# A change to a kernel

A Trainium2 kernel in raw Bass. Each change is traced through the code before it is run; then its result is given, and at the end why.

## The inputs

From the reference program:

~~~python
kernel_name = 'mk_decoder_postln_d2_seqx_r4_aec3b8'
~~~

The reference program's inputs, by name, type and shape:

~~~text
x: float32 [32, 128, 256]
ctx_1024: float32 [32, 128, 256]
mask_BxS2_bk0: bool [32, 128]
L0_attn_a_param: float32 [256]
L0_attn_w_in: float32 [8, 32, 32]
L0_attn_b_in: float32 [8, 32]
L0_attn_w_a: float32 [8, 32, 32]
L0_attn_b_a: float32 [8, 32]
L0_xattn_Wq: float32 [256, 256]
L0_xattn_Wk: float32 [256, 256]
L0_xattn_Wv: float32 [256, 256]
L0_ffn_wg: float32 [256, 8]
L0_ffn_w1: float32 [8, 256, 1024]
L0_ffn_b1: float32 [8, 1024]
L0_ffn_w2: float32 [8, 1024, 256]
L0_ffn_b2: float32 [8, 256]
L1_attn_wq: float32 [256, 2, 128]
L1_attn_wk: float32 [256, 2, 128]
L1_attn_wv: float32 [256, 2, 128]
L1_attn_wo: float32 [2, 128, 256]
L1_xattn_Wq: float32 [256, 256]
L1_xattn_bq: float32 [256]
L1_xattn_Wk: float32 [256, 256]
L1_xattn_bk: float32 [256]
L1_xattn_Wv: float32 [256, 256]
L1_xattn_bv: float32 [256]
L1_xattn_Wo: float32 [256, 256]
L1_xattn_bo: float32 [256]
L1_ffn_hasher_w: float32 [32, 256]
L1_ffn_keys: float32 [64, 32]
L1_ffn_values_down: float32 [64, 256, 32]
L1_ffn_values_up: float32 [64, 32, 256]
L1_ffn_scale: float32 [1]
~~~

## The kernel

This version passes the check below. Parts that the changes do not touch are left out, as marked.

~~~python
from contextlib import ExitStack
import numpy as np
import concourse.bass as bass
from concourse import mybir
F32 = mybir.dt.float32
BF16 = mybir.dt.bfloat16
F32R = mybir.dt.float32r
I32 = mybir.dt.int32
U8 = mybir.dt.uint8
ALU = mybir.AluOpType
ACT = mybir.ActivationFunctionType
AX = mybir.AxisListType.X
P = 128
B, S, D = 32, 128, 256
NC_ = D // P
UB = 2
T = UB * S
UNITS = B // UB
LN_EPS = 1e-5
# ... lines 20 to 29 left out
def constants():
# ... lines 31 to 38 left out
    inv = (f(1.0) / scale).astype(f)
# ... lines 40 to 73 left out
    at, parts, where = 0, [], {}
# ... lines 75 to 81 left out
        self.nc, self.start, self.tile, self.size, self.at = nc, start, tile, size, 0
    def reset(self, at=0):
        self.at = at
# ... lines 85 to 107 left out
        self.fixed = isinstance(i, int)
# ... lines 109 to 116 left out
    def back(self, k):
        return Unit(self.i, self.c - k, self.m)
    def at(self, k, count):
        u = self.back(k)
        return u if not u.fixed or 0 <= u.n < count else None
# ... lines 122 to 131 left out
def done(eng, sem, u, per=1):
    if u.fixed and u.n < 0:
        return
    eng.wait_ge(sem, (u.n + 1) * per)
def landed(eng, sems, u, per=1):
    if u.fixed and u.n < 0:
        return
    eng.wait_ge(sems[u.p], (u.div(2) + 1) * (16 * per))
def landed4(eng, sems, u, per=1):
    if u.fixed and u.n < 0:
        return
    eng.wait_ge(sems[u.c % 4], (u.div(4) + 1) * (16 * per))
def decoder(nc, a, where, out):
    ctx = ExitStack()
    with ctx:
        def sb(name, shape, dt=F32):
            return ctx.enter_context(nc.sbuf_tensor(name, shape, dt))
        in_use = []
        def sem(name):
            in_use.append(nc.alloc_semaphore(name))
            return in_use[-1]
        def sem2(name):
            return [sem(name + "_0"), sem(name + "_1")]
        psum = ctx.enter_context(nc.psum_tensor("psum", [P, 8, 512], F32))
        def bank(k):
            return psum[:, k, :]
# ... lines 158 to 160 left out
        cF_d = nc.dram_tensor("cF_d", [UNITS, P, NC_ * T], F32, kind="Internal").ap()
        x2_d = nc.dram_tensor("x2_d", [B, S, D], F32, kind="Internal").ap()
        x4_d = nc.dram_tensor("x4_d", [B, S, D], F32, kind="Internal").ap()
        x5_d = nc.dram_tensor("x5_d", [B, S, D], F32, kind="Internal").ap()
        kv_d = nc.dram_tensor("kv_d", [UNITS, P, 2, NC_ * T], F32, kind="Internal").ap()
        y_d = nc.dram_tensor("y_d", [SLOTS, D], F32, kind="Internal").ap()
        x_u, ctx_u, out_u = units(a["x"]), units(a["ctx_1024"]), units(out)
        x2_u, x4_u, x5_u = units(x2_d), units(x4_d), units(x5_d)
# ... lines 169 to 173 left out
        def table(name):
            at, n = where[name]
            return const[:, at:at + n]
# ... lines 177 to 182 left out
        w_route = sb("w_route", [P, NC_, E0])
# ... lines 184 to 207 left out
        wait_cell = sb("wait_cell", [1, 2])
        minus_half = sb("minus_half", [P, UB, 1])
        logits = sb("logits", [P, B, E0])
# ... lines 211 to 213 left out
        s_const, s_zero, s_diag, s_tables, s_weights = (sem("s_" + n) for n in ("const", "zero", "diag", "tables", "weights"))
# ... lines 215 to 218 left out
        loads, tables_in, weights_in = [], [(const[:, P:], a["constants"][:, P:])], []
        vec_src = [("L0_attn_a_param", 2), ("L0_attn_b_in", 2), ("L0_attn_b_a", 2),
                   ("L1_xattn_bq", 2), ("L1_xattn_bk", 2), ("L0_ffn_b1", E0 * HID0 // P)]
        at = 0
# ... lines 223 to 292 left out
        def setup_pool(pool):
# ... lines 294 to 297 left out
            for dst, src in tables_in:
                pool.dma_start(dst, src).then_inc(s_tables, 16)
            for dst, src in weights_in:
                pool.dma_start(dst, src).then_inc(s_weights, 16)
# ... lines 302 to 317 left out
        def setup_vector(dve):
            dve.wait_ge(s_const, 16 * N_EARLY)
            nc.vector.tensor_scalar(mask_f[:, :], mask_in[:, :], -BIG, None, ALU.mult).then_inc(s_maskf, 1)
# ... lines 321 to 323 left out
            nc.vector.tensor_scalar(hgate_b[:, :], vec[:, V_BIN:V_BIN + 4], 0.5, None, ALU.mult).then_inc(s_setup, 1)
# ... lines 325 to 332 left out
            nc.vector.tensor_scalar(pdecay[:, :], ndecay[:, :], 0.5, None, ALU.mult).then_inc(s_setup, 1)
            dve.wait_ge(s_setup, 4)
            nc.vector.tensor_scalar(ndecay[:, :], ndecay[:, :], -0.5, None, ALU.mult).then_inc(s_setup, 1)
            nc.vector.memset(mask_one[:, :], -BIG).then_inc(s_setup, 1)
            nc.vector.tensor_copy(ident_bf[:, :], ident).then_inc(s_setup, 1)
        def setup_tables(dve):
            dve.wait_ge(s_tables, 16)
            nc.vector.tensor_scalar(kb_par[:, 0, :], vec[:, V_BK:V_BK + 2], table("even_heads"), None,
                                    ALU.mult).then_inc(s_setup, 1)
            nc.vector.tensor_scalar(kb_par[:, 1, :], vec[:, V_BK:V_BK + 2], table("odd_heads"), None,
                                    ALU.mult).then_inc(s_setup, 1)
            nc.vector.tensor_copy(causal_bf[:, :], table("causal")).then_inc(s_setup, 1)
# ... lines 345 to 349 left out
        add("tensor", setup_tensor)
        add("vector", setup_vector)
        def ln_bn(dve, u, src, stats, sems):
            for b in range(UB):
# ... lines 354 to 360 stand in the diff
                ins = nc.vector.bn_aggr(stats[:, b, 6:8], stats[:, b, 0:6])
            ins.then_inc(s_st, 1)
        def ln_eps(dve, u, stats, sems):
            done(dve, sems[0], u, 2)
            nc.vector.tensor_scalar(stats[:, :, 9:10], stats[:, :, 7:8], LN_EPS, None, ALU.add).then_inc(sems[1], 1)
        def ln_stats(dve, u, src, stats, sems):
            ln_bn(dve, u, src, stats, sems)
            ln_moments(dve, u, stats, sems)
            ln_eps(dve, u, stats, sems)
        def ln_apply(dve, u, src, dst, stats, sems):
            s_st, s_ag, s_rs, s_out = sems
            done(dve, s_rs, u)
            for b in range(UB):
                ins = nc.vector.tensor_scalar(dst[:, b, :], src[:, b, :], stats[:, b, 6:7], stats[:, b, 8:9],
                                              ALU.subtract, ALU.mult)
            ins.then_inc(s_out, 1)
        def rstd(pool, u, stats, sems):
            s_st, s_ag, s_rs, s_out = sems
            done(pool, s_ag, u)
            nc.gpsimd.tensor_tensor(stats[:, :, 8:9], stats[:, :, 9:10], minus_half[:, :, :], ALU.pow).then_inc(s_rs, 1)
        def to_feature(dst, src):
            for c in range(NC_):
                for b in range(UB):
                    ins = nc.tensor.transpose(dst[:, c * T + b * S:c * T + (b + 1) * S],
                                              src[:, b, c * P:(c + 1) * P], ident)
            return ins
# ... lines 387 to 398 left out
        def chunks(ap):
            return ap.rearrange("p (c t) -> p c t", c=NC_)
# ... lines 401 to 404 left out
        def seqs(ap):
            return ap.rearrange("p (b d) -> p b d", b=UB)
        def low_part(dst, src, high):
            return nc.vector.tensor_tensor(dst, src, high.bitcast(F32), ALU.subtract)
        def matmul_split(dst, left, right, start, stop):
            for k, (a_, b_) in enumerate(((0, 0), (0, 1), (1, 0))):
                ins = nc.tensor.matmul(dst, left[a_], right[b_], start=start and k == 0, stop=stop and k == 2,
                                       skip_group_check=True)
            return ins
        pool_cell = sb("pool_cell", [1, 8])
        def carry(pool, k):
            nc.gpsimd.tensor_tensor(pool_cell[:, k:k + 1], pool_cell[:, 7:8], pool_cell[:, 7:8], ALU.add)
# ... lines 417 to 464 stand in the diff
                if t.fixed and t.n == UNITS:
                    m_weights(sp, Unit(0, 0))
                    m_weights(sp, Unit(0, 2))
                if t.fixed and t.n == UNITS + 1:
                    for k in range(2):
                        landed(sp, a_cst, Unit(0, 2 + k))
                    for k in range(4):
                        kv_load(sp, Unit(0, k, 4))
            pipelined(sp, UNITS, A_LAG, step)
        def a_tensor(pe):
            pe.wait_ge(s_vec, 1)
            pe.wait_ge(s_mask, 1)
            def project(dst, name, src, par=False):
                for m in range(NC_):
                    for c in range(NC_):
                        ws = w[name][:, c, m::2] if par else w[name][:, c, m * P:(m + 1) * P]
                        ins = nc.tensor.matmul(dst[:, m * T:(m + 1) * T], ws, src[:, c, :],
# ... lines 482 to 511 stand in the diff
                        for c in range(NC_):
# ... lines 513 to 565 stand in the diff
                    to_feature(bank(2), A["x"][:, u0.p]).then_inc(aT_x, 1)
                if t.fixed and t.n == UNITS + A_LAG - 2:
                    for read in (a_tha, a_thx, a_xF, a_cF):
                        pe.wait_ge(read, UNITS)
                    pe.wait_ge(s_late, 16 * N_LATE)
                    kv_project(pe, Unit(0, 0, 4))
            pipelined(pe, UNITS, A_LAG, step)
        def a_scalar(act):
# ... lines 574 to 580 stand in the diff
                    nc.scalar.activation(A["m"][:, u2.p], A["a"][:, u2.p], ACT.Square, scale=0.5).then_inc(a_sq, 1)
                    done(act, a_sq, u2)
                    nc.scalar.activation(A["m"][:, u2.p], A["m"][:, u2.p], ACT.Sqrt, bias=0.25,
                                         scale=-1.0).then_inc(a_rt, 1)
                if u1:
                    done(act, a_gate, u1)
                    for c in range(NC_):
                        ins = nc.scalar.activation(A["tha"][:, u1.p, c, :], bank(3)[:, c * T:(c + 1) * T], ACT.Tanh,
                                                   bias=hgate_b[:, 2 + c:3 + c], scale=0.5)
                    ins.then_inc(a_tha, 1)
                    done(act, a_g1, u1.back(2))
                    for c in range(NC_):
                        ins = nc.scalar.activation(A["thx"][:, u1.p, c, :], bank(2)[:, c * T:(c + 1) * T], ACT.Tanh,
                                                   bias=hgate_b[:, c:c + 1], scale=0.5)
                    ins.then_inc(a_thx, 1)
                    done(act, a_tha, u1)
                    done(act, a_r, u1.back(2))
                    done(act, a_sq, u1.back(2))
                    for c in range(NC_):
                        ins = nc.scalar.activation(A["a"][:, u1.p, c, :], A["tha"][:, u1.p, c, :], ACT.Exp,
                                                   bias=ndecay[:, c:c + 1], scale=ndecay[:, c:c + 1])
                    ins.then_inc(a_dec, 1)
                    done(act, a_u, u1.back(2))
                    for c in range(NC_):
                        ins = nc.scalar.activation(seq(A["inv"][:, u1.p, c, :])[:, :, 1:S],
# ... lines 606 to 633 stand in the diff
                    nc.scalar.activation(A["xF"][:, u0.p], chunks(bank(2)), ACT.Copy).then_inc(a_xF, 1)
            pipelined(act, UNITS, A_LAG, step)
        def a_vector(dve):
            def bc(name, n):
                return table(name)[:, None, :].broadcast_to([P, n, S])
            def xpos(src, cos, sin, t1, t2, s_t):
                q = src.rearrange("p (c b s) -> p c b s", c=NC_, b=UB)
                nc.vector.tensor_tensor(t1.rearrange("p c (b s) -> p (c b) s", b=UB),
                                        src.rearrange("p (n s) -> p n s", s=S), bc(cos, NC_ * UB),
                                        ALU.mult).then_inc(s_t, 1)
                turn = table(sin).rearrange("p (c s) -> p c s", c=NC_)[:, :, None, :]
# ... lines 645 to 654 stand in the diff
                    p = u2.p
                    flat = {n: A[n][:, p].rearrange("p c t -> p (c t)") for n in ("inv", "h")}
                    flat |= {n: A[n].rearrange("p c t -> p (c t)") for n in ("u", "r")}
                    done(dve, a_thx, u2)
                    done(dve, a_mg, u2.back(2))
                    nc.vector.scalar_tensor_tensor(A["g"][:, p], A["thx"][:, p], 1.0, A["xF"][:, p], ALU.add,
                                                   ALU.mult).then_inc(a_g1, 1)
                    done(dve, a_cap, u2)
                    nc.vector.tensor_tensor_scan(flat["u"], flat["inv"], table("cap"), 1.0, ALU.mult,
                                                 ALU.min).then_inc(a_u, 1)
                    done(dve, a_u, u2)
# ... lines 666 to 699 stand in the diff
                    nc.vector.tensor_scalar(A["a"][:, u1.p], A["a"][:, u1.p], 1.0 - A_EPS, None,
                                            ALU.min).then_inc(a_min, 1)
# ... lines 702 to 711 stand in the diff
            dve.wait_ge(a_init, 3)
# ... lines 713 to 721 stand in the diff
                    done(pool, a_rt, u2)
                    done(pool, a_g1, u2)
                    done(pool, a_r1, u2.back(2))
                    nc.gpsimd.tensor_tensor(A["h"][:, u2.p], A["m"][:, u2.p], A["g"][:, u2.p],
                                            ALU.mult).then_inc(a_mg, 1)
                    done(pool, a_mg, u2)
                    nc.gpsimd.tensor_tensor(A["h"][:, u2.p], A["h"][:, u2.p],
                                            table("scan_eps")[:, :, None].broadcast_to([P, NC_, T]),
                                            ALU.add).then_inc(a_xe, 1)
# ... lines 731 to 749 stand in the diff
        add("sync", a_sync)
        add("tensor", a_tensor)
        add("scalar", a_scalar)
# ... lines 753 to 774 left out
        KV["cF"] = arena_y.take([P, 4, NC_, T])
# ... lines 776 to 780 left out
        def r_vector(dve):
# ... lines 782 to 786 left out
            def over_e(ap, n=B):
                return ap[:, :, None].broadcast_to([P, n, E0])
# ... lines 789 to 795 left out
            dve.wait_ge(a_lg, UNITS)
            dve.wait_ge(aT_x2, UNITS)
# ... lines 798 to 829 left out
            for part in range(R_PARTS):
# ... lines 831 to 834 left out
                then(nc.vector.tensor_tensor(R["block_id"][:, at, :],
                                             flat["slot2"][:, at, None].broadcast_to([P, n, NB + 1]),
                                             table("block")[:, None, :].broadcast_to([P, n, NB + 1]), ALU.is_ge))
                first = (part * n) % B
                nc.vector.tensor_tensor(R["block_id"][:, at, :], R["block_id"][:, at, :],
                                        table("token")[:, first:first + n, None].broadcast_to([P, n, NB + 1]),
                                        ALU.mult).then_inc(r_oh, 1)
# ... lines 842 to 851 left out
        def r_ranks(pe):
            pe.wait_ge(r_v, RV_ONEHOT)
            oh = R["oh"].rearrange("p c b e -> p (c b e)")
            nc.tensor.matmul(bank(0), table("before"), oh, start=True, stop=True)
            nc.tensor.matmul(bank(1), table("ones"), oh, start=True, stop=True).then_inc(r_rank, 1)
# ... lines 857 to 867 left out
        def kv_load(sp, u):
            done(sp, kv_p, u.back(4))
            sp.dma_start(KV["cF"][:, u.c % 4].rearrange("p c t -> p (c t)"), cF_d[u.n]).then_inc(kv_in[u.c % 4], 16)
        def kv_project(pe, u):
            landed4(pe, kv_in, u)
            done(pe, kv_s, u.back(2), 2)
            project_features(bank(2 + 2 * u.p), "L1_xattn_Wk", KV["cF"][:, u.c % 4])
# ... lines 875 to 881 stand in the diff
                if n == 1:
                    r_ranks(pe)
                if n == 5:
# ... lines 885 to 890 left out
        def kv_scalar(act):
            def step(u):
                done(act, kv_p, u)
                landed4(act, kv_st, u.back(4))
                nc.scalar.activation(KV["kv"][:, u.c % 4, 0], bank(2 + 2 * u.p), ACT.Copy).then_inc(kv_s, 1)
                nc.scalar.activation(KV["kv"][:, u.c % 4, 1], bank(3 + 2 * u.p), ACT.Copy).then_inc(kv_s, 1)
            for n in range(KV_FIRST):
                step(Unit(0, n, 4))
        def r_sync(sp):
            sp.wait_ge(s_setup, N_SETUP)
            for k in range(2):
                sp.wait_ge(a_cst[k], 16 * per_parity)
            sp.wait_ge(a_lg, UNITS)
# ... lines 904 to 949 left out
        def m_gpsimd(pool):
            for k in range(2):
                pool.wait_ge(a_st[k], 16 * per_parity)
# ... lines 953 to 1014 left out
        def m_scalar(act):
            def step(t):
# ... lines 1017 to 1033 left out
                if u0:
                    done(act, m_T, u0)
                    done(act, m_hp, u0.back(2), HC)
                    for c in range(NC_):
                        nc.scalar.activation(M["xF"][:, u0.p, 0, c, :], bank(c), ACT.Copy).then_inc(m_xh, 1)
# ... lines 1039 to 1051 left out
        def m_vector(dve):
            def step(t):
# ... lines 1054 to 1072 left out
                if u0:
                    done(dve, m_hp, u0.back(2), HC)
                    for c in range(NC_):
                        dve.wait_ge(m_xh, u0.n * NC_ + (c + 1))
                        low_part(M["xF"][:, u0.p, 1, c, :], bank(c), M["xF"][:, u0.p, 0, c, :]).then_inc(m_xF, 1)
# ... lines 1078 to 1122 left out
        c_x3F, c_q2, c_k2, c_vs, c_ex, c_pTs, c_os = (
            sem("c_" + n) for n in ("x3F", "q2", "k2", "vs", "ex", "pTs", "os"))
        c_qt, c_qr, c_kt, c_kr, c_mx, c_sub, c_sum, c_p, c_r4 = (
            sem("c_" + n) for n in ("qt", "qr", "kt", "kr", "mx", "sub", "sum", "p", "r4"))
        ln3 = [sem("ln3_" + n) for n in ("st", "ag", "rs", "out")]
        ln4 = [sem("ln4_" + n) for n in ("st", "ag", "rs", "out")]
# ... lines 1129 to 1137 left out
        def kv_rest_load(sp, k):
            sp.dma_start(KV["cF_rest"][:, k].rearrange("p c t -> p (c t)"),
                         cF_d[KV_FIRST + k]).then_inc(kr_in[k], 16)
# ... lines 1141 to 1147 left out
        def kv_rest_scalar(act):
            for k in range(KV_REST):
                act.wait_ge(kr_p, k + 1)
                landed4(act, kr_st, Unit(0, k - 4, 4))
                for j in range(2):
                    nc.scalar.activation(KV["kv_rest"][:, k % 4, j], bank(4 + 2 * (k % 2) + j),
                                         ACT.Copy).then_inc(kr_s, 1)
                act.wait_ge(kr_s, 2 * (k + 1))
                act.dma_start(kv_d[KV_FIRST + k], KV["kv_rest"][:, k % 4]).then_inc(kr_st[k % 4], 16)
        def c_sync(sp):
            def step(t):
# ... lines 1159 to 1162 left out
                if u:
                    done(sp, c_mix, u.back(2), 2)
                    sp.dma_start(C["x2"][:, u.p], x2_u[u.n]).then_inc(c_in[u.p], 16)
# ... lines 1166 to 1169 left out
                if t.fixed and t.n == 0:
                    sp.dma_start(X["mask_u8"], a["mask"].rearrange("(a b) s -> a (b s)", a=1)
                                 .broadcast_to([P, B * S])).then_inc(x_mask_in, 16)
# ... lines 1173 to 1178 left out
        def ln_shift(dve, u, stats, sems):
            done(dve, sems[0], u, 2)
            done(dve, sems[2], u.back(1), 2)
            nc.vector.tensor_scalar(stats[:, :, 9:10], stats[:, :, 7:8], LN_EPS, None, ALU.add)
            nc.vector.tensor_scalar(stats[:, :, 10:11], stats[:, :, 6:7], -1.0, None, ALU.mult).then_inc(sems[1], 1)
        def root_and_shift(pool, u, stats, sems):
            done(pool, sems[1], u)
            done(pool, sems[3], u.back(1))
            nc.gpsimd.tensor_tensor(stats[:, :, 8:9], stats[:, :, 9:10], minus_half[:, :, :], ALU.pow).then_inc(sems[2], 1)
            pool.wait_ge(sems[2], u.n * 2 + 1)
            nc.gpsimd.tensor_tensor(stats[:, :, 11:12], stats[:, :, 10:11], stats[:, :, 8:9],
                                    ALU.mult).then_inc(sems[2], 1)
        def ln_result(act, u, src, dst, stats, sems):
            done(act, sems[2], u, 2)
# ... lines 1193 to 1195 left out
            ins.then_inc(sems[3], 1)
        def c_gpsimd(pool):
# ... lines 1198 to 1200 left out
            def step(t):
# ... lines 1202 to 1204 left out
                if u:
                    landed(pool, c_y, u.back(2), 4)
                    nc.gpsimd.tensor_copy(c_idx_t[:, u.p], slot_g[:, :, bass.ds(u.n * UB, UB)]).then_inc(c_idx, 1)
# ... lines 1208 to 1227 left out
        def c_tensor(pe):
            kv_rest_tensor(pe)
            def project(u, k, name, s_out, read):
                for r in read:
                    done(pe, r, u.back(1))
                for h in range(H1):
                    for c in range(NC_):
                        ins = nc.tensor.matmul(bank(k)[:, h * T:(h + 1) * T], w[name][:, c, h * P:(h + 1) * P],
                                               C["x3F"][:, c, :], start=(c == 0), stop=(c == NC_ - 1))
                ins.then_inc(s_out, 1)
            def step(t):
                u1, u2, u3 = (t.at(k, UNITS) for k in (2, 3, 4))
                if u1:
                    done(pe, c_x3, u1)
                    done(pe, c_x3F, u1.back(1))
                    to_feature(bank(0), C["x3"][:, u1.c % 4]).then_inc(c_x3T, 1)
# ... lines 1244 to 1301 left out
        def c_scalar(act):
            kv_rest_scalar(act)
            def step(t):
                u0, u1, u2, u3, u4 = (t.at(k, UNITS) for k in (1, 2, 3, 4, 5))
                if u1:
                    done(act, c_x3T, u1)
                    done(act, c_v, u1.back(1))
                    nc.scalar.activation(C["x3F"], chunks(bank(0)), ACT.Copy).then_inc(c_x3F, 1)
                if u3:
                    done(act, c_pT, u3)
                    done(act, c_o, u3.back(1))
                    nc.scalar.activation(C["pT"], heads(bank(5)), ACT.Copy).then_inc(c_pTs, 1)
# ... lines 1314 to 1316 left out
                if u1:
                    done(act, c_q, u1)
                    done(act, c_S, u1.back(2))
                    nc.scalar.activation(C["q"][64:P, u1.p], bank(1)[64:P, :].rearrange("p (h t) -> p h t", h=H1),
                                         ACT.Copy).then_inc(c_q2, 1)
                if u3:
                    done(act, c_o, u3)
                    done(act, c_wo, u3.back(1))
                    nc.scalar.activation(C["oF"], chunks(bank(6)), ACT.Copy).then_inc(c_os, 1)
# ... lines 1326 to 1336 left out
                if u1:
                    done(act, c_k, u1)
                    done(act, c_S, u1.back(1))
                    nc.scalar.activation(C["k"][64:P], bank(2)[64:P, :].rearrange("p (h t) -> p h t", h=H1),
                                         ACT.Copy).then_inc(c_k2, 1)
# ... lines 1342 to 1350 left out
                if u1:
                    done(act, c_v, u1)
                    done(act, c_o, u1.back(2))
                    nc.scalar.activation(C["v"][:, u1.p], seqs(bank(3)), ACT.Copy).then_inc(c_vs, 1)
# ... lines 1355 to 1359 left out
        def c_vector(dve):
            def rope_products(src, dst, t2, s_t):
# ... lines 1362 to 1367 left out
                nc.vector.tensor_tensor(t3[32:64], s3[0:32], tb("rope_sin", 0, 32), ALU.mult).then_inc(s_t, 1)
# ... lines 1369 to 1374 left out
            def step(t):
                u0, u1, u2, u4 = (t.at(k, UNITS) for k in (1, 2, 3, 5))
                if u4:
                    done(dve, c_wo, u4)
                    done(dve, c_x4, u4.back(1))
                    nc.vector.tensor_tensor(C["r4"], seqs(bank(7)), C["x3"][:, u4.c % 4], ALU.add).then_inc(c_r4, 1)
# ... lines 1381 to 1400 left out
                if u2:
# ... lines 1402 to 1405 left out
                    nc.vector.tensor_scalar(C["less"], C["mx"], 1.0 / P, None, ALU.mult).then_inc(c_sub, 1)
# ... lines 1407 to 1452 left out
        x_xF, x_qs, x_ks, x_ex, x_mT = (
            sem("x_" + n) for n in ("xF", "qs", "ks", "ex", "mT"))
        x_vs, x_mx, x_rec, x_at, x_r, x_xb, x_one = (
            sem("x_" + n) for n in ("vs", "mx", "rec", "at", "r", "xb", "one"))
        ln5 = [sem("ln5_" + n) for n in ("st", "ag", "rs", "out")]
# ... lines 1458 to 1499 left out
        def e_prepare(pool, u):
# ... lines 1501 to 1511 left out
            nc.gpsimd.tensor_copy(X["mask"][:, u.p, :],
                                  X["mask_u8"][:, bass.ds(u.n * T, T)]).then_inc(x_mask, 1)
# ... lines 1514 to 1516 left out
            nc.gpsimd.tensor_copy(X["mask_key"][:, u.p, :],
                                  mask_key[:, bass.ds(u.n * UB, UB)]).then_inc(x_mkey, 1)
# ... lines 1519 to 1533 left out
        def e_turn(pe, u, k):
            landed(pe, x_in, u, 2)
            to_feature(bank(k), X["x4"][:, u.p]).then_inc(x_xT, 1)
# ... lines 1537 to 1539 left out
        def e_take_turned(act, u, k):
            done(act, x_xT, u)
            done(act, x_q, u.back(1))
            nc.scalar.activation(X["x4F"], chunks(bank(k)), ACT.Copy).then_inc(x_xF, 1)
# ... lines 1544 to 2179 left out
def kernel(**inputs):
# ... lines 2181 to 2183 left out
    table, where = constants()
# ... lines 2185 to 2199 left out
~~~

## The check

Each version is built for the chip and then run in the instruction-level simulator with its race detector on. The run must end, and the outputs must be finite and agree with the reference within bounds. A version can fail by a data race, a semaphore race, a deadlock, NaN or inf, wrong values, a read of memory that it has not written, or a refusal by the build. The simulator fills memory that was never written with NaN and refuses most reads of bytes that still belong to an earlier tile. The race detector takes semaphore waits and drains, with what follows from them, as order. Queue order serves between TensorE's matmuls and transposes, except in the row-tile case below; on another engine it does not order a compute instruction's write after an earlier compute instruction's read, whatever the distance. It also counts as data races, when nothing orders them, two engines on one PSUM bank and 32-partition quadrant, reads included; two matmuls from different row tiles of one tiling mode into one bank and quadrant; and two Pool instructions in which different Q7 cores both read or both write the same 16 partitions, the cores being counted from each operand's start partition. A wait on an engine's compute instruction covers its earlier compute instructions. Most reads of SBUF or PSUM bytes last written under another tensor's name are refused, padding included.

## Change 1, to the kernel above

~~~diff
--- before.py
+++ after.py
@@ -354,7 +354,7 @@
                 ins = nc.vector.bn_stats(stats[:, b, 0:6], src[:, b, :])
             ins.then_inc(sems[0], 1)
         def ln_moments(dve, u, stats, sems, cell=0):
-            s_st, s_ag, s_rs, s_out = sems
+            s_st = sems[0]
             dve.wait_ge(s_st, u.n * 2 + 1)
             nc.vector.memset(wait_cell[:, cell:cell + 1], 0.0)
             for b in range(UB):
@@ -417,48 +417,50 @@
         A = {}
         for n in ("x", "cx"):
             A[n] = arena_x.take([P, 2, UB, D])
-        for n in ("xF", "cF", "thx", "tha", "a", "inv", "m", "g", "h", "r1", "x1F", "kr", "x2F"):
+        for n in ("xF", "cF", "thx", "tha", "a", "inv", "m", "g", "h", "r1", "kr", "x2F"):
             A[n] = arena_x.take([P, 2, NC_, T])
         A["qp"] = arena_x.take([P, 2, NC_, T])
         A["qr"] = arena_x.take([P, 2, NC_, T])
         for n in ("u", "r", "t1", "t2"):
             A[n] = arena_x.take([P, NC_, T])
-        for n in ("x1", "x2", "v"):
+        for n in ("rT", "x2", "v"):
             A[n] = arena_x.take([P, 2, UB, D])
         arena_y.reset(12800)
         A["r2"] = arena_y.take([P, UB, D])
         A["sc"] = arena_y.take([P, 2, UB, S])
         A_st1 = sb("A_st1", [P, UB, 10])
+        A_eps = sb("A_eps", [P, 2, UB, 1])
         A_st2 = sb("A_st2", [P, UB, 10])
         a_in, a_inc, a_cst = sem2("a_in"), sem2("a_inc"), sem2("a_cst")
-        aT_x, aT_c, aT_r1, aT_x1, aT_x2 = (sem("aT_" + n) for n in ("x", "c", "r1", "x1", "x2"))
+        aT_x, aT_c, aT_r1, aT_x2 = (sem("aT_" + n) for n in ("x", "c", "r1", "x2"))
+        a_sum, a_centred = sem("a_sum"), sem("a_centred")
         a_gate, a_k, a_v, a_q, a_score, a_ret, a_logit = (
             sem("a_" + n) for n in ("gate", "k", "v", "q", "score", "ret", "logit"))
-        a_xF, a_cF, a_thx, a_tha, a_dec, a_vs, a_x1F, a_x2F, a_lg = (
-            sem("a_" + n) for n in ("xF", "cF", "thx", "tha", "dec", "vs", "x1F", "x2F", "lg"))
+        a_xF, a_cF, a_thx, a_tha, a_dec, a_vs, a_rT, a_x2F, a_lg = (
+            sem("a_" + n) for n in ("xF", "cF", "thx", "tha", "dec", "vs", "rT", "x2F", "lg"))
         a_init, a_inv, a_min, a_cap, a_sq, a_rt, a_g1, a_u, a_r, a_mg, a_xe, a_h, a_r1 = (
             sem("a_" + n) for n in ("init", "inv", "min", "cap", "sq", "rt", "g1", "u", "r", "mg", "xe", "h", "r1"))
         a_qp, a_qr, a_kt, a_kr, a_sc, a_r2 = (sem("a_" + n) for n in ("qp", "qr", "kt", "kr", "sc", "r2"))
-        ln1 = [sem("ln1_" + n) for n in ("st", "ag", "rs", "out")]
+        ln1 = [sem("ln1_" + n) for n in ("st", "ag")]
         ln2 = [sem("ln2_" + n) for n in ("st", "ag", "rs", "out")]
-        a_x1, a_x2 = ln1[3], ln2[3]
+        a_x2 = ln2[3]
         a_st = sem2("a_st")
-        A_LAG = 6
+        A_LAG = 5
         def a_sync(sp):
             def step(t):
-                u0, u3, u4, u6 = (t.at(k, UNITS) for k in (0, 3, 4, 6))
+                u0, u2, u3, u5 = (t.at(k, UNITS) for k in (0, 2, 3, 5))
                 if u0 and not (u0.fixed and u0.n == 0):
                     done(sp, aT_x, u0.back(2))
                     sp.dma_start(A["x"][:, u0.p, :, :], x_u[u0.n]).then_inc(a_in[u0.p], 16)
+                if u2:
+                    done(sp, aT_c, u2.back(2))
+                    sp.dma_start(A["cx"][:, u2.p, :, :], ctx_u[u2.n]).then_inc(a_inc[u2.p], 16)
                 if u3:
-                    done(sp, aT_c, u3.back(2))
-                    sp.dma_start(A["cx"][:, u3.p, :, :], ctx_u[u3.n]).then_inc(a_inc[u3.p], 16)
-                if u4:
-                    done(sp, a_cF, u4)
-                    sp.dma_start(cF_d[u4.n], A["cF"][:, u4.p].rearrange("p c t -> p (c t)")).then_inc(a_cst[u4.p], 16)
-                if u6:
-                    done(sp, a_x2, u6)
-                    sp.dma_start(x2_u[u6.n], A["x2"][:, u6.p, :, :]).then_inc(a_st[u6.p], 16)
+                    done(sp, a_cF, u3)
+                    sp.dma_start(cF_d[u3.n], A["cF"][:, u3.p].rearrange("p c t -> p (c t)")).then_inc(a_cst[u3.p], 16)
+                if u5:
+                    done(sp, a_x2, u5)
+                    sp.dma_start(x2_u[u5.n], A["x2"][:, u5.p, :, :]).then_inc(a_st[u5.p], 16)
                 if t.fixed and t.n == 2:
                     for dst, src in late:
                         sp.dma_start(dst, src).then_inc(s_late, 16)
@@ -482,30 +484,38 @@
                                                start=(c == 0), stop=(c == NC_ - 1))
                 return ins
             def step(t):
-                u0, u1, u3, u4, u5, u6 = (t.at(k, UNITS) for k in (0, 1, 3, 4, 5, 6))
+                u0, u1, u2, u3, u4, u5 = (t.at(k, UNITS) for k in range(6))
                 if u3:
                     done(pe, a_r1, u3)
-                    done(pe, a_x1F, u3.back(1))
+                    done(pe, a_rT, u3.back(1))
+                    done(pe, ln1[0], u3.back(1), 2)
                     for b in range(UB):
                         for c in range(NC_):
                             ins = nc.tensor.transpose(bank(1)[:, b * D + c * P:b * D + (c + 1) * P],
                                                       A["r1"][:, u3.p, c, b * S:(b + 1) * S], ident)
                     ins.then_inc(aT_r1, 1)
-                if u5:
-                    done(pe, a_qr, u5)
-                    done(pe, a_kr, u5)
-                    done(pe, a_lg, u5.back(2))
+                if t.fixed and t.n == 3:
+                    pe.wait_ge(s_weights, 16 * len(weights_in))
+                    pe.wait_ge(s_tables, 16)
+                    for c in range(NC_):
+                        ins = nc.tensor.matmul(bank(4)[:, 0:D], table("ones"), w["L0_xattn_Wq"][:, c, :],
+                                               start=(c == 0), stop=(c == NC_ - 1))
+                    ins.then_inc(a_sum, 1)
+                if u4:
+                    done(pe, a_qr, u4)
+                    done(pe, a_kr, u4)
+                    done(pe, a_lg, u4.back(2))
                     for b in range(UB):
                         for c in range(NC_):
                             ins = nc.tensor.matmul(bank(7)[:, b * S:(b + 1) * S],
-                                                   A["kr"][:, u5.p, c, b * S:(b + 1) * S],
-                                                   A["qr"][:, u5.p, c, b * S:(b + 1) * S],
+                                                   A["kr"][:, u4.p, c, b * S:(b + 1) * S],
+                                                   A["qr"][:, u4.p, c, b * S:(b + 1) * S],
                                                    start=(c == 0), stop=(c == NC_ - 1))
                     ins.then_inc(a_score, 1)
                 if u1:
                     done(pe, a_xF, u1)
-                    if u4:
-                        done(pe, a_cF, u4)
+                    if u3:
+                        done(pe, a_cF, u3)
                     if t.fixed and t.n == 1:
                         pe.wait_ge(s_diag, 16 * len(diag))
                     for g in range(2):
@@ -513,53 +523,48 @@
                             ins = nc.tensor.matmul(bank(2 + g)[:, c * T:(c + 1) * T], gate_w[:, g, c, :],
                                                    A["xF"][:, u1.p, c, :], start=True, stop=True)
                     ins.then_inc(a_gate, 1)
+                if u3:
+                    done(pe, a_cF, u3)
+                    done(pe, a_kt, u3.back(1), 2)
+                    project(bank(5), "L0_xattn_Wk", A["cF"][:, u3.p], par=True).then_inc(a_k, 1)
                 if u4:
-                    if t.fixed and t.n == 4:
-                        pe.wait_ge(s_weights, 16 * len(weights_in))
-                    done(pe, a_cF, u4)
-                    done(pe, a_kt, u4.back(1), 2)
-                    project(bank(5), "L0_xattn_Wk", A["cF"][:, u4.p], par=True).then_inc(a_k, 1)
+                    done(pe, a_sc, u4)
+                    done(pe, a_vs, u4)
+                    for b in range(UB):
+                        ins = nc.tensor.matmul(bank(6)[:, b * D:(b + 1) * D], A["sc"][:, u4.p, b, :],
+                                               A["v"][:, u4.p, b, :], start=True, stop=True)
+                    ins.then_inc(a_ret, 1)
+                if u3:
+                    if t.fixed and t.n == 3:
+                        pe.wait_ge(a_centred, 1)
+                    done(pe, a_qp, u3.back(1), 2)
+                    project(bank(4), "L0_xattn_Wq", A["r1"][:, u3.p], par=True).then_inc(a_q, 1)
                 if u5:
-                    done(pe, a_sc, u5)
-                    done(pe, a_vs, u5)
-                    for b in range(UB):
-                        ins = nc.tensor.matmul(bank(6)[:, b * D:(b + 1) * D], A["sc"][:, u5.p, b, :],
-                                               A["v"][:, u5.p, b, :], start=True, stop=True)
-                    ins.then_inc(a_ret, 1)
-                if u4:
-                    done(pe, a_x1F, u4)
-                    done(pe, a_qp, u4.back(1), 2)
-                    project(bank(4), "L0_xattn_Wq", A["x1F"][:, u4.p], par=True).then_inc(a_q, 1)
-                if u6:
-                    done(pe, a_x2, u6)
-                    done(pe, a_x2F, u6.back(1))
-                    to_feature(bank(0), A["x2"][:, u6.p]).then_inc(aT_x2, 1)
-                if u3:
-                    done(pe, a_x1, u3)
-                    to_feature(bank(1), A["x1"][:, u3.p]).then_inc(aT_x1, 1)
-                if u6:
-                    done(pe, a_x2F, u6)
-                    if u5:
-                        done(pe, a_sc, u5)
+                    done(pe, a_x2, u5)
+                    done(pe, a_x2F, u5.back(1))
+                    to_feature(bank(0), A["x2"][:, u5.p]).then_inc(aT_x2, 1)
+                    done(pe, a_x2F, u5)
+                    if u4:
+                        done(pe, a_sc, u4)
                     for b in range(UB):
                         for c in range(NC_):
                             ins = nc.tensor.matmul(bank(7)[:, 256 + b * E0:256 + (b + 1) * E0],
-                                                   A["x2F"][:, u6.p, c, b * S:(b + 1) * S], w_route[:, c, :],
+                                                   A["x2F"][:, u5.p, c, b * S:(b + 1) * S], w_route[:, c, :],
                                                    start=(c == 0), stop=(c == NC_ - 1))
                     ins.then_inc(a_logit, 1)
-                if u4:
-                    done(pe, a_r2, u4.back(1))
+                if u3:
+                    done(pe, a_r2, u3.back(1))
                     for b in range(UB):
                         for c in range(NC_):
                             ins = nc.tensor.matmul(bank(6)[:, b * D:(b + 1) * D],
-                                                   A["cF"][:, u4.p, c, b * S:(b + 1) * S],
+                                                   A["cF"][:, u3.p, c, b * S:(b + 1) * S],
                                                    w["L0_xattn_Wv"][:, c, :], start=(c == 0), stop=(c == NC_ - 1))
                     ins.then_inc(a_v, 1)
-                if u3:
-                    landed(pe, a_inc, u3)
+                if u2:
+                    landed(pe, a_inc, u2)
                     if u1:
                         done(pe, a_tha, u1)
-                    to_feature(bank(3), A["cx"][:, u3.p]).then_inc(aT_c, 1)
+                    to_feature(bank(3), A["cx"][:, u2.p]).then_inc(aT_c, 1)
                 if u0:
                     landed(pe, a_in, u0)
                     done(pe, a_thx, u0.back(1))
@@ -574,7 +579,7 @@
             act.wait_ge(s_setup, N_DECAY)
             act.wait_ge(a_init, 2)
             def step(t):
-                u0, u1, u2, u3, u4, u6 = (t.at(k, UNITS) for k in (0, 1, 2, 3, 4, 6))
+                u0, u1, u2, u3, u5 = (t.at(k, UNITS) for k in (0, 1, 2, 3, 5))
                 if u2:
                     done(act, a_min, u2)
                     done(act, a_mg, u2.back(2))
@@ -606,28 +611,28 @@
                                                    seq(A["tha"][:, u1.p, c, :])[:, :, 0:S - 1], ACT.Exp,
                                                    bias=pdecay[:, c:c + 1], scale=pdecay[:, c:c + 1])
                     ins.then_inc(a_inv, 1)
-                if u6:
-                    done(act, aT_x2, u6)
-                    done(act, a_logit, u6.back(2))
-                    nc.scalar.activation(A["x2F"][:, u6.p], chunks(bank(0)), ACT.Copy).then_inc(a_x2F, 1)
+                if u5:
+                    done(act, aT_x2, u5)
+                    done(act, a_logit, u5.back(2))
+                    nc.scalar.activation(A["x2F"][:, u5.p], chunks(bank(0)), ACT.Copy).then_inc(a_x2F, 1)
                 if u3:
-                    done(act, aT_x1, u3)
-                    done(act, a_q, u3.back(2))
-                    nc.scalar.activation(A["x1F"][:, u3.p], chunks(bank(1)), ACT.Copy).then_inc(a_x1F, 1)
-                if u6:
-                    done(act, a_logit, u6)
-                    nc.scalar.activation(logits[:, bass.ds(u6.n * UB, UB), :],
+                    done(act, aT_r1, u3)
+                    done(act, a_r2, u3.back(2))
+                    nc.scalar.activation(A["rT"][:, u3.p], seqs(bank(1)), ACT.Copy).then_inc(a_rT, 1)
+                if u5:
+                    done(act, a_logit, u5)
+                    nc.scalar.activation(logits[:, bass.ds(u5.n * UB, UB), :],
                                          bank(7)[:, 256:256 + UB * E0].rearrange("p (b e) -> p b e", e=E0),
                                          ACT.Copy).then_inc(a_lg, 1)
-                if u4:
-                    done(act, a_v, u4)
-                    done(act, a_ret, u4.back(2))
-                    nc.scalar.activation(A["v"][:, u4.p], seqs(bank(6)), ACT.Copy).then_inc(a_vs, 1)
                 if u3:
-                    done(act, aT_c, u3)
-                    done(act, a_v, u3.back(2))
-                    landed(act, a_cst, u3.back(2))
-                    nc.scalar.activation(A["cF"][:, u3.p], chunks(bank(3)), ACT.Copy).then_inc(a_cF, 1)
+                    done(act, a_v, u3)
+                    done(act, a_ret, u3.back(2))
+                    nc.scalar.activation(A["v"][:, u3.p], seqs(bank(6)), ACT.Copy).then_inc(a_vs, 1)
+                if u2:
+                    done(act, aT_c, u2)
+                    done(act, a_v, u2.back(2))
+                    landed(act, a_cst, u2.back(2))
+                    nc.scalar.activation(A["cF"][:, u2.p], chunks(bank(3)), ACT.Copy).then_inc(a_cF, 1)
                 if u0:
                     done(act, aT_x, u0)
                     done(act, a_r1, u0.back(2))
@@ -645,10 +650,19 @@
                 nc.vector.tensor_tensor(t2.rearrange("p c (b s) -> p c b s", b=UB), q,
                                         turn.broadcast_to([P, NC_, UB, S]), ALU.mult).then_inc(s_t, 1)
             def step(t):
-                u1, u2, u3, u4, u5 = (t.at(k, UNITS) for k in (1, 2, 3, 4, 5))
+                u1, u2, u3, u4 = (t.at(k, UNITS) for k in (1, 2, 3, 4))
                 if u3:
                     done(dve, aT_r1, u3)
-                    ln_stats(dve, u3, seqs(bank(1)), A_st1, ln1)
+                    ln_bn(dve, u3, seqs(bank(1)), A_st1, ln1)
+                    ln_moments(dve, u3, A_st1, ln1)
+                    done(dve, ln1[0], u3, 2)
+                    nc.vector.tensor_scalar(A_eps[:, u3.p], A_st1[:, :, 7:8], LN_EPS, LN_EPS, ALU.add,
+                                            ALU.mult).then_inc(ln1[1], 1)
+                if t.fixed and t.n == 3:
+                    dve.wait_ge(a_sum, 1)
+                    nc.vector.scalar_tensor_tensor(w["L0_xattn_Wq"][:, :, :],
+                                                   bank(4)[:, None, 0:D].broadcast_to([P, NC_, D]), -1.0 / D,
+                                                   w["L0_xattn_Wq"][:, :, :], ALU.mult, ALU.add).then_inc(a_centred, 1)
                 if t.fixed and t.n == 2:
                     setup_tables(dve)
                 if u2:
@@ -666,34 +680,35 @@
                     done(dve, a_min, u2)
                     nc.vector.tensor_tensor(quads(A["r"])[:, :, 1:S], quads(A["a"][:, p])[:, :, 0:S - 1],
                                             quads(A["u"])[:, :, 0:S - 1], ALU.max).then_inc(a_r, 1)
-                if u5:
-                    done(dve, a_score, u5)
-                    done(dve, a_ret, u5.back(2))
-                    nc.vector.tensor_tensor(A["sc"][:, u5.p], bank(7)[:, 0:UB * S].rearrange("p (b s) -> p b s", b=UB),
+                if u4:
+                    done(dve, a_score, u4)
+                    done(dve, a_ret, u4.back(2))
+                    nc.vector.tensor_tensor(A["sc"][:, u4.p], bank(7)[:, 0:UB * S].rearrange("p (b s) -> p b s", b=UB),
                                             bc("decay_t", UB), ALU.mult).then_inc(a_sc, 1)
-                if u4:
-                    done(dve, a_k, u4)
-                    done(dve, a_kr, u4.back(1))
+                if u3:
+                    done(dve, a_k, u3)
+                    done(dve, a_kr, u3.back(1))
                     xpos(bank(5), "xpos_k_cos", "xpos_k_sin", A["t1"], A["t2"], a_kt)
                 if u2:
                     done(dve, a_xe, u2)
                     done(dve, a_r, u2)
                     nc.vector.tensor_tensor_scan(flat["h"], flat["r"], flat["h"], 0.0, ALU.mult,
                                                  ALU.add).then_inc(a_h, 1)
-                if u5:
-                    done(dve, a_ret, u5)
-                    nc.vector.tensor_tensor(A["r2"][:, :, :], seqs(bank(6)), A["x1"][:, u5.p],
+                if u4:
+                    done(dve, a_ret, u4)
+                    done(dve, a_rT, u4)
+                    nc.vector.tensor_tensor(A["r2"][:, :, :], seqs(bank(6)), A["rT"][:, u4.p],
                                             ALU.add).then_inc(a_r2, 1)
+                    done(dve, a_r2, u4)
+                    ln_bn(dve, u4, A["r2"], A_st2, ln2)
+                    ln_moments(dve, u4, A_st2, ln2)
+                    done(dve, ln2[0], u4, 2)
+                    done(dve, ln1[1], u4)
+                    nc.vector.tensor_tensor(A_st2[:, :, 9:10], A_st2[:, :, 7:8], A_eps[:, u4.p],
+                                            ALU.add).then_inc(ln2[1], 1)
                 if u3:
-                    done(dve, aT_x1, u3.back(2))
-                    done(dve, a_r2, u3.back(2))
-                    ln_apply(dve, u3, seqs(bank(1)), A["x1"][:, u3.p], A_st1, ln1)
-                if u5:
-                    done(dve, a_r2, u5)
-                    ln_stats(dve, u5, A["r2"], A_st2, ln2)
-                if u4:
-                    done(dve, a_q, u4)
-                    done(dve, a_qr, u4.back(1))
+                    done(dve, a_q, u3)
+                    done(dve, a_qr, u3.back(1))
                     xpos(bank(4), "xpos_q_cos", "xpos_q_sin", A["qp"][:, 0], A["qp"][:, 1], a_qp)
                 if u1:
                     done(dve, a_dec, u1)
@@ -702,10 +717,10 @@
                     done(dve, a_inv, u1)
                     nc.vector.tensor_scalar(A["inv"][:, u1.p], A["inv"][:, u1.p], 1.0 / (1.0 - A_EPS), None,
                                             ALU.max).then_inc(a_cap, 1)
-                if u5:
-                    done(dve, aT_x2, u5.back(2))
-                    landed(dve, a_st, u5.back(2))
-                    ln_apply(dve, u5, A["r2"], A["x2"][:, u5.p], A_st2, ln2)
+                if u4:
+                    done(dve, aT_x2, u4.back(2))
+                    landed(dve, a_st, u4.back(2))
+                    ln_apply(dve, u4, A["r2"], A["x2"][:, u4.p], A_st2, ln2)
             for p in range(2):
                 nc.vector.memset(quads(A["inv"][:, p])[:, :, 0:1], BIG).then_inc(a_init, 1)
             nc.vector.memset(quads(A["r"])[:, :, 0:1], 0.0).then_inc(a_init, 1)
@@ -713,9 +728,7 @@
             pipelined(dve, UNITS, A_LAG, step)
         def a_gpsimd(pool):
             def step(t):
-                u2, u3, u4, u5 = (t.at(k, UNITS) for k in (2, 3, 4, 5))
-                if u3:
-                    rstd(pool, u3, A_st1, ln1)
+                u2, u3, u4 = (t.at(k, UNITS) for k in (2, 3, 4))
                 if u2:
                     if t.fixed and t.n == 2:
                         pool.wait_ge(s_tables, 16)
@@ -731,19 +744,20 @@
                 if u2:
                     done(pool, a_h, u2)
                     done(pool, aT_r1, u2.back(2))
+                    done(pool, a_q, u2.back(2))
                     nc.gpsimd.tensor_tensor(A["r1"][:, u2.p], A["h"][:, u2.p], A["xF"][:, u2.p],
                                             ALU.add).then_inc(a_r1, 1)
-                if u4:
-                    kr = A["kr"][:, u4.p]
-                    done(pool, a_kt, u4, 2)
-                    done(pool, a_score, u4.back(2))
+                if u3:
+                    kr = A["kr"][:, u3.p]
+                    done(pool, a_kt, u3, 2)
+                    done(pool, a_score, u3.back(2))
                     nc.gpsimd.tensor_tensor(kr[:, 0, :], A["t1"][:, 0, :], A["t2"][:, 1, :], ALU.add)
                     nc.gpsimd.tensor_tensor(kr[:, 1, :], A["t1"][:, 1, :], A["t2"][:, 0, :], ALU.add).then_inc(a_kr, 1)
-                if u5:
-                    rstd(pool, u5, A_st2, ln2)
                 if u4:
-                    qr = A["qr"][:, u4.p]
-                    done(pool, a_qp, u4, 2)
+                    rstd(pool, u4, A_st2, ln2)
+                if u3:
+                    qr = A["qr"][:, u3.p]
+                    done(pool, a_qp, u3, 2)
                     nc.gpsimd.tensor_tensor(qr[:, 0, :], A["qp"][:, 0, 0, :], A["qp"][:, 1, 1, :], ALU.add)
                     nc.gpsimd.tensor_tensor(qr[:, 1, :], A["qp"][:, 0, 1, :], A["qp"][:, 1, 0, :], ALU.add).then_inc(a_qr, 1)
             pipelined(pool, UNITS, A_LAG, step)
@@ -875,7 +889,7 @@
             project_rows(bank(3 + 2 * u.p), "L1_xattn_Wv", KV["cF"][:, u.c % 4]).then_inc(kv_p, 1)
         def kv_tensor(pe):
             for s, per in ((a_dec, 1), (a_vs, 1), (a_qr, 1), (a_qp, 2), (a_kt, 2), (a_r2, 1), (a_sc, 1),
-                           (a_x1F, 1), (a_x2F, 1), (a_lg, 1)):
+                           (a_rT, 1), (a_x2F, 1), (a_lg, 1)):
                 pe.wait_ge(s, UNITS * per)
             for n in range(1, KV_FIRST):
                 kv_project(pe, Unit(0, n, 4))
~~~

### Trace

1. Inventory, in diff order.
 - `ln_moments`: unpacks only `sems[0]`.
 - Buffers: `x1F` dropped, `x1` becomes `rT` [P,2,UB,D], new `A_eps` [P,2,UB,1].
 - Semaphores: `aT_x1`, `a_x1F`, `a_x1` go; `a_sum`, `a_centred`, `a_rT` come; `ln1` shrinks to two; `A_LAG` goes from 6 to 5.
 - `a_sync`: context load at u2, cF store at u3, x2 store at u5.
 - `a_tensor`: bank 1 transposes `r1` once; a column-sum matmul goes into bank 4 at t=3; the Q projection reads `r1`; later stages move one step earlier.
 - `a_scalar`: copies bank 1 to `rT`; x2F, logits, v and cF move earlier.
 - `a_vector`: bank 1 statistics, `A_eps`, centring of Wq in place, r2 from `rT`, ln2 with the scaled epsilon.
 - `a_gpsimd`: `rstd` for ln1 removed; `r1` also waits on `a_q`.
 - `kv_tensor`: waits on `a_rT`.

2. Is the algebra right? Let r have mean m and s² = var+eps. Centred Wq is W minus column sum over D, so r·Wc = (r−m)·W, which is s times the old q. xpos, decay and retention are linear in q per query row. So r2' = s·r2 + m, and ln2 removes m. Its variance is s²·var2, so epsilon must be eps·s² = (var1+eps)·eps. The line `LN_EPS, LN_EPS, ALU.add, ALU.mult` gives exactly that, and it is added to `A_st2[:, :, 7:8]`. The values close.

3. Is the centring ordered? PE waits for weights and tables, multiplies `table("ones")` by Wq over c=0,1 into bank 4, and increments `a_sum`. DVE waits `a_sum` 1, then reads bank 4 and rewrites Wq; PE waits `a_centred` 1 before the first Q projection. The instruction has one PSUM tensor input and one SBUF input, which is legal. Bank 4 is next written by that projection, behind the same wait. Closed.

4. Lag and trips. The last x2 work, unit 15, falls at t=20 and the former lag put it at t=21, in line with the new `A_LAG`. The body of `pipelined` is left out, so how it treats an odd lag is not judged. `kv_project` for unit 0 falls at t=19; `a_cF` of unit 15 is made at t=17. Its four UNITS waits can be met.

5. `r1` slots. Pool writes unit n at t=n+2, waiting `aT_r1` and `a_q` of n−2. Unit n−2 is projected at t=n+1, one step before. Both readers are covered, and there is no cycle.

6. `A_st1` reuse on DVE. The epsilon op of unit n reads 7:8; `bn_aggr` of n+1 rewrites it. Before that aggregate stands `dve.wait_ge(s_st, u.n * 2 + 1)`, met by the later `bn_stats`, which covers the earlier epsilon op. `bn_stats` of n+1 overwrites 0:6 after `done(dve, ln1[0], u3, 2)` covered the last aggregate. Closed.

7. Bank 1, writer side. PE writes unit n after `done(pe, a_rT, u3.back(1))` and `done(pe, ln1[0], u3.back(1), 2)`. So PE is ordered after both readers of unit n−1.

8. Bank 1, the two readers against each other. DVE does `done(dve, aT_r1, u3)` and then `ln_bn(dve, u3, seqs(bank(1)), A_st1, ln1)`. ACT does `done(act, aT_r1, u3)`, `done(act, a_r2, u3.back(2))` and then copies `seqs(bank(1))` to `rT`. Both cover all 128 partitions of bank 1. Is anything between them? DVE does not wait `a_rT` for this unit before `bn_stats`, and ACT never waits `ln1[0]`. An indirect order has to be looked for.

9. Trip t=3, unit 0. Before the copy ACT waits:
 - `a_min` of 1 (DVE step 2) and its own `a_sq`;
 - `a_gate` of 2 from PE step 3;
 - `a_g1`, `a_r`, `a_u` of 0, all DVE step 2, and its own `a_tha` and `a_sq`;
 - then `aT_r1` of 0; `a_r2` of −2 is skipped.

 PE before gate 2 has waited `a_r1`, weights, tables, `a_xF` and `a_cF` of 0. `a_centred` is waited only later, before the Q projection. None of these follows DVE step 3, whose first work is the `bn_stats` of unit 0. In the other direction, DVE needs only `aT_r1` of 0 there, which PE issues without any wait on ACT's copy. The two reads are unordered.

10. Trip t=4, unit 1. `u5` is still None, so ACT has no `aT_x2` wait; `a_gate` of 3 is issued on PE before `done(pe, a_sc, u4)`. DVE's `bn_stats` of unit 1 again has no edge to ACT's copy.

11. Middle trip, t=8, unit 5. ACT waits `aT_x2` of 3 first. PE issued that after `done(pe, a_sc, u4)` for unit 4, and DVE made `a_sc` of 4 after the statistics of unit 5. So in steady state the copy follows the statistics. This order is missing in the trips t=3 and t=4, where `u5` is None.

12. Does the pair count? The Trainium skill's page "PSUM — Partial Sum Buffer" says two different engines on one bank and quadrant collide, with ScalarE read against VectorE read included. The check likewise counts reads. The removed code had ACT read bank 1 after `aT_x1`, and PE made that only after `a_x1`, which followed the DVE reads; the change lost this separation.

13. Remaining places. Bank 7: score of n waits `a_lg` of n−2, whose logits were computed in the preceding step. Bank 6: v of u3 waits `a_r2` of u3−1, and ret waits `a_vs`. Bank 3: gates at t wait `a_cF` of u3, the unit turned at t−1. `rT` slot: ACT waits `a_r2` of n−2, DVE waits `a_rT` of n. `A_eps` alternates, and its reader waits `ln1[1]`. These close.

14. Weighing. Values, slots and waits otherwise hold, and no cycle appears. The fault met first is the pair of unordered reads of bank 1 in step 3, `bn_stats` on DVE and the `rT` copy on ACT. By wait order it exists on every schedule. The forecast is a data race in the form of a PSUM bank conflict.

Verdict before the run: it fails with a data race (chance of passing: 6 in 100).

### Result

The version failed with a data race.

~~~text
PsumBankConflict: PSUM bank conflict (core 0): Activation READ(psum) and the earlier DVE READ(psum) both use PSUM bank 1, partitions 0-31, and nothing orders them: the earlier instruction is DVE instruction #26 and engine Activation is only synchronized with DVE instructions through #23.
Prior Instruction I-4442 : DVE BNStats out=[dt.float32@A_st1_set+10:[[20, 128], [1, 6]]] in=[dt.float32@psum_set+768:[[4096, 128], [1, 256]]]  update:S[ln1_st]++1
Current Instruction I-3475 : ACT Activation wait:S[aT_r1]>=1 out=[dt.float32@arena_x_set+18432:[[23168, 128], [1, 512]]] in=[dt.float32@psum_set+512:[[4096, 128], [1, 512]], 0, 1, 0] func=ActivationFunctionType.Copy  update:S[a_rT]++1
~~~

## Trying a fix

Step 8 names the pair and step 9 the trip: DVE #26 is the `BNStats` updating `ln1_st` at +768, the second sequence's half, while the `aT_r1` >= 1 `Activation` into `a_rT` knows DVE only through #23. The `rT` copy lacks a wait on `ln1[0]`.

~~~diff
--- before.py
+++ after.py
@@ -619,4 +619,5 @@
                     done(act, aT_r1, u3)
                     done(act, a_r2, u3.back(2))
+                    done(act, ln1[0], u3, 2)
                     nc.scalar.activation(A["rT"][:, u3.p], seqs(bank(1)), ACT.Copy).then_inc(a_rT, 1)
                 if u5:
~~~

A count of 2(n+1) on `ln1[0]` comes after both `bn_stats` of the unit, so ACT's copy follows DVE's reads on every trip. DVE makes these statistics first in its step, needing only `aT_r1` and earlier trips, so no cycle appears. The next unit's increments follow `a_rT` through PE, so the wait is not raced. The remaining risk is a fault this one hid, such as the left-out `pipelined` with an odd lag. Chance of passing: 86 in 100.

The patched version failed with a data race.

~~~text
RaceCondition: Single-core race (core 0)
WRITE(arena_x) without proper synchronization with prior op READ(arena_x) that updates a_st_0 to 128, but this WRITE only waited on a_st_0 >= 112. The prior op is SDMA packets on HWDGE queue of SP (qSPDynamicHW) engines 0,1,2,3,4,5,6,7,8,9,10,11,12,13,14,15 (#101 on engine 0).
Prior Instruction I-224 :  SP DMACopy wait:S[ln2_out]>=15 out=[dt.float32@x2_d_set+917504:[[256, 128], [32768, 2], [1, 256]]] in=[dt.float32@arena_x_set+19456:[[23168, 128], [256, 2], [1, 256]]] queue=qSPDynamicHW mode=Copy oob_is_err=True cce_op=AluOpType.bypass single_packet=False ant_dge_precooked=True  update:S[a_st_0]+=16
Current Instruction I-5001 : DVE TensorReduce wait:S[aT_x2]>=16 out=[dt.float32@arena_x_set+19776:[[23168, 128], [1, 32]]] in=[dt.float32@logits_set:[[256, 128], [8, 32], [1, 8]]] op=AluOpType.max axis=AxisListType.X  update:S[r_v]++1
~~~

### A second try, on top of the first

The first fault is gone: no bank 1 conflict is reported, and a fault it hid shows. I-224 is SP's store of unit 14 (917504 / 65536 = 14), reading `x2` slot 0 at +19456 and raising `a_st_0` to 128. I-5001, DVE's `TensorReduce` with `r_v`, writes +19776 to +19807, inside that slot, knowing only 112; `aT_x2` >= 16 does not cover the DMA. Dropping `x1F` moved every later tile down 1024: formerly `x1` held 19456 to 20479 and `x2` began at 20480. The next phase's addresses did not move, and its waits fit the old neighbours. A repair must keep `x2` off those bytes. A filler in `x1F`'s place restores all later offsets, putting `rT` where `x1` was; a wait on `a_st` in `r_vector` would order only DVE.

~~~diff
--- before.py
+++ after.py
@@ -418,5 +418,5 @@
         for n in ("x", "cx"):
             A[n] = arena_x.take([P, 2, UB, D])
-        for n in ("xF", "cF", "thx", "tha", "a", "inv", "m", "g", "h", "r1", "kr", "x2F"):
+        for n in ("xF", "cF", "thx", "tha", "a", "inv", "m", "g", "h", "r1", "pad", "kr", "x2F"):
             A[n] = arena_x.take([P, 2, NC_, T])
         A["qp"] = arena_x.take([P, 2, NC_, T])
~~~

`x2` returns to 20480 and the reduce lands in `rT`'s slot 0. ACT's last write there is covered by DVE's `a_rT` wait, and DVE's last read precedes `a_x2` and so `aT_x2`. The space total equals the original kernel's. The remaining risk is a left-out tenant that waits on too little for `rT`, now written by ACT, or a value fault that no run has yet reached. Chance of passing: 84 in 100.

The patched version passed the check.

The pass confirms both edits together; the first failed alone, the second was not run alone, and the patched version was not run on a chip. It cures both races. ACT now also waits for `bn_aggr`, where `u.n * 2 + 1` would do, and `x1F`'s saved space is lost. Not "The space total equals": `A_eps` adds four words. Not "only DVE": `pe.wait_ge(r_v, RV_ONEHOT)` would inherit it. Nor "must keep `x2` off those bytes": a DVE wait for the full count of `a_st_0` before the reduce would also order the reported pair. Apart from the reduce in the message, what the second try says of the next phase's addresses and waits rests on left-out lines.

## Why change 1 failed

The check and the PSUM page both state the first rule: two engines must not use one bank and quadrant unordered, reads included. In the kernel before the change ACT read bank 1 only after `aT_x1`, which PE issued after `done(pe, a_x1, u3)`, so after all DVE reads.

The second rule is that an engine's write over bytes that a DMA reads must be ordered after that DMA's reads, for instance by a wait for that DMA's full completion count, made by the engine itself or inherited from another engine. `aT_x2` shows that PE has read `x2`, not that SP's store has. With `x1F` in the layout, those bytes belonged to `x1`, which no DMA read; its readers, PE and DVE, came before `a_x2`, and so before `aT_x2`.

On a chip. The page measured ScalarE-read with VectorE-read raising `PSUM_COLLISION` and returning wrong data, so on a chip overlapping reads would be expected to raise the same error and mostly return wrong data (not run).

The trace in hindsight. Steps 8 and 9 decided the first fault: two readers behind one `aT_r1`, with no edge between them at t=3. Steps 10 and 11 hold as well: at t=8, `aT_x2` of 3 follows `a_sc` of 4, which follows the statistics of 5, so only t=3 and t=4 lack the order.

The second fault lies in what step 1 lists as "`x1F` dropped". Steps 13 and 14 closed slots by their own readers and writers and did not ask which addresses had moved under the next phase. So the words "Values, slots and waits otherwise hold" in step 14 are false: slot 0 of `x2` had moved under the `TensorReduce`.

Step 4 left the body of `pipelined` unjudged; the patched version keeps `A_LAG = 5` and passes, which settles that doubt for the simulator. The same pass supports the algebra of step 2 and the centring of step 3, both unchanged there.

To carry over. When a change makes a second engine read a PSUM bank straight after the same producer's increment, look for an order between the two readers, direct or through other waits, in the first trips above all, where later-stage waits that would order them are skipped. When it drops, adds or resizes a tile in an arena, recount the offsets behind it and ask which later writer now meets a tile whose last accesses it is not ordered after, a DMA's reads included.
